# A change to a kernel

A Trainium2 kernel in Tile. Each change is traced through the code before it is run; then its result is given, and at the end why.

## The inputs

From the reference program:

~~~python
kernel_name = 'mk_prb_d1_jaxref_r8_fd708a'
_drawn_inputs = setup_inputs
def setup_inputs(seed: int=0):
    np.random.seed(seed)
    _w = jnp.asarray
    def _L0_attn_setup():
        import jax, jax.numpy as jnp
        import numpy as np
        N_HEADS = 16
        LOCAL_WINDOW = 64
        ROPE_BASE = 10000.0
        def _rotate_half(x):
            x1 = x[..., 0::2]
            x2 = x[..., 1::2]
            return jnp.stack((-x2, x1), axis=-1).reshape(x.shape)
        def _rope_cache(T, hd, dtype):
            half = hd // 2
            inv_freq = 1.0 / ROPE_BASE ** (jnp.arange(half, dtype=dtype) / half)
            t = jnp.arange(T, dtype=dtype)
            freqs = t[:, None] * inv_freq[None, :]
            cos = jnp.repeat(jnp.cos(freqs), 2, axis=-1)
            sin = jnp.repeat(jnp.sin(freqs), 2, axis=-1)
            return (cos, sin)
        key = jax.random.key(seed)
        k1, k2, k3, k4 = jax.random.split(key, 4)
        B, T, C = (2, 256, 128)
        x = jax.random.normal(k1, (B, T, C), dtype=jnp.float32)
        Wqkv = jax.random.normal(k2, (3 * C, C), dtype=jnp.float32) * 0.02
        Wproj = jax.random.normal(k3, (C, C), dtype=jnp.float32) * 0.02
        bproj = jax.random.normal(k4, (C,), dtype=jnp.float32) * 0.02
        return {'x': x, 'Wqkv': Wqkv, 'Wproj': Wproj, 'bproj': bproj}
    _L0_attn_in = _L0_attn_setup()
    def _L0_ffn_setup():
        import jax, jax.numpy as jnp
        import numpy as np
        NUM_EXPERTS = 8
        TOP_K = 2
        D = 128
        H = 4 * D
        B, S = (4, 256)
        key = jax.random.key(seed)
        ks = jax.random.split(key, 8)
        s = 0.02
        return {'x': jax.random.normal(ks[0], (B, S, D), dtype=jnp.float32), 'gate_w': jax.random.normal(ks[1], (NUM_EXPERTS, D), dtype=jnp.float32) * s, 'gate_b': jnp.zeros((NUM_EXPERTS,), dtype=jnp.float32), 'w1': jax.random.normal(ks[2], (NUM_EXPERTS, D, H), dtype=jnp.float32) * s, 'b1': jnp.zeros((NUM_EXPERTS, H), dtype=jnp.float32), 'w2': jax.random.normal(ks[3], (NUM_EXPERTS, H, D), dtype=jnp.float32) * s, 'b2': jnp.zeros((NUM_EXPERTS, D), dtype=jnp.float32)}
    _L0_ffn_in = _L0_ffn_setup()
    _d = {'L0_attn_x': _L0_attn_in['x'], 'L0_attn_Wqkv': _L0_attn_in['Wqkv'], 'L0_attn_Wproj': _L0_attn_in['Wproj'], 'L0_attn_bproj': _L0_attn_in['bproj'], 'L0_ffn_gate_w': _L0_ffn_in['gate_w'], 'L0_ffn_gate_b': _L0_ffn_in['gate_b'], 'L0_ffn_w1': _L0_ffn_in['w1'], 'L0_ffn_b1': _L0_ffn_in['b1'], 'L0_ffn_w2': _L0_ffn_in['w2'], 'L0_ffn_b2': _L0_ffn_in['b2']}
    _x0 = _d['L0_attn_x']
    _d['L0_attn_x'] = jax.random.normal(jax.random.fold_in(jax.random.key(seed), 1), (32, 256, 128), dtype=_x0.dtype)
    del _x0
    return _d
def setup_inputs(seed=0):
    import zlib
    import numpy as np
    out = dict(_drawn_inputs(seed))
    spreads = {'L0_ffn_gate_b': (0.0, 0.1), 'L0_ffn_b1': (0.0, 0.48), 'L0_ffn_b2': (0.0, 0.1)}
    factors = {'L0_attn_Wqkv': 6.39, 'L0_attn_Wproj': 6.27, 'L0_attn_bproj': 2.773}
    for name, (base, spread) in spreads.items():
        noise = np.random.default_rng([zlib.crc32(name.encode()), seed]).standard_normal(out[name].shape)
        drawn = base * np.exp(spread * noise) if base else spread * noise
        out[name] = jnp.asarray(drawn.astype(out[name].dtype))
    for name, factor in factors.items():
        out[name] = (out[name] * factor).astype(out[name].dtype)
    return out
~~~

## The kernel

This version passes the check below. Parts that the changes do not touch are left out, as marked.

~~~python
import math
from contextlib import ExitStack
import numpy as np
import concourse.bass as bass
import concourse.tile as tile
from concourse import mybir
from concourse.masks import make_identity
from concourse._compat import with_exitstack
F32 = mybir.dt.float32
I32 = mybir.dt.int32
BF16 = mybir.dt.bfloat16
AF = mybir.ActivationFunctionType
ALU = mybir.AluOpType
AX = mybir.AxisListType
PSUM = bass.MemoryType.PSUM
P = 128
NH = 16
HD = 8
WIN = 64
T = 256
NE = 8
EPS = 1e-5
ROPE_BASE = 10000.0
NEG = -1.0e30
TB = 512
# ... lines 26 to 31 stand in the diff
C_MK = 256
C_PICK = 448
C_COS = 704
C_SIN = 960
# ... lines 36 to 45 stand in the diff
    c = np.zeros((P, C_ALL), f)
    p = np.arange(P)
    e = np.arange(NE)
    c[:, C_PRE : C_PRE + P] = p[:, None] < p[None, :]
    c[:, C_TIE : C_TIE + NE] = NE - e
# ... lines 51 to 57 stand in the diff
    c[:, C_MQ : C_MQ + 2 * HB] = np.where(ok & (k >= HB), f(0), f(NEG))
    c[:, C_MQ + 2 * HB : C_MQ + 4 * HB] = np.where(ok, f(0), f(NEG))
    q = np.arange(HB)[None, :]
    c[:, C_MK : C_MK + HB] = np.where(q >= r, f(0), f(NEG))
    c[:, C_MK + HB : C_MK + 2 * HB] = np.where(q <= r, f(0), f(NEG))
    c[:, C_MK + 2 * HB : C_MK + 3 * HB] = NEG
    for i in range(4):
        at = C_PICK + HB * i
        c[:HB, at : at + HB] = np.eye(HB, dtype=f)
        c[HB + 3 * i : HB + 3 * i + 3, at : at + HB] = 1
    half = HD // 2
# ... lines 69 to 75 stand in the diff
    ctx: ExitStack,
    tc: tile.TileContext,
    x: bass.AP,
    wqkv: bass.AP,
    wproj: bass.AP,
    bproj: bass.AP,
    gate_w: bass.AP,
    gate_b: bass.AP,
    w1: bass.AP,
    b1: bass.AP,
    w2: bass.AP,
    b2: bass.AP,
    cst: bass.AP,
    zero: bass.AP,
    out: bass.AP,
):
    nc = tc.nc
    B, _, D = x.shape
    H = w1.shape[2]
# ... lines 95 to 100 stand in the diff
    def kept(name, shape, dtype=F32):
        return keep.tile(shape, dtype, tag=name, name=name)
    EN = mybir.EngineType
    ctx.enter_context(
        tc.manual_schedule(engines={EN.PE, EN.DVE, EN.Activation, EN.SP, EN.Pool})
    )
    pools = ExitStack()
    def pool(name, bufs, **kw):
        return pools.enter_context(tc.tile_pool(name=name, bufs=bufs, **kw))
    fixed, work = pool("fixed", 1), pool("work", 2)
    ps_m, ps_s = pool("ps_m", 2, space=PSUM), pool("ps_s", 1, space=PSUM)
    ps_y = pool("ps_y", 2, space=PSUM)
    early = ExitStack()
    xnp = early.enter_context(tc.tile_pool(name="xnp", bufs=1))
    small = early.enter_context(tc.tile_pool(name="small", bufs=2))
    xns = [xnp.tile([P, NT, ROW], F32, tag=f"xn{u}", name=f"xn{u}") for u in range(NU)]
    raw = ExitStack()
    rawp = raw.enter_context(tc.tile_pool(name="raw", bufs=1))
# ... lines 119 to 126 stand in the diff
        nc.sync.dma_start(
            out=xu, in_=xf[u * TB : (u + 1) * TB, :].rearrange("(n p) d -> p n d", p=P)
# ... lines 129 to 160 stand in the diff
        for t in range(3):
            nc.tensor.transpose(pw[:, t * D : (t + 1) * D], wqkv_n[:, t, :], ident)
        nc.vector.tensor_copy(wT[:, 2, :], pw[:, 2 * D : 3 * D])
        for t in range(2):
# ... lines 165 to 187 stand in the diff
    pick_i = kept("pick_i", [NR, 4, HB], BF16)
    own, nxt, non = (slice(C_MK + HB * n, C_MK + HB * (n + 1)) for n in range(3))
    def masks():
        nc.vector.tensor_copy(
            mq, c[:, C_MQ : C_MQ + 4 * HB].rearrange("p (n k) -> p n k", n=2)
        )
        nc.vector.tensor_copy(unit2[0:HB, :], ident[0:HB, 0:HB])
        nc.vector.tensor_copy(unit2[HB:P, :], ident[HB:P, HB:P])
        nc.vector.tensor_copy(unit, ident)
        nc.vector.tensor_copy(
            pick_i, c[0:NR, C_PICK : C_PICK + 4 * HB].rearrange("p (i k) -> p i k", i=4)
        )
    def norm(u, small, misc):
        st = small.tile([P, NT, 6], F32, tag="st", name=f"st{u}")
        mv = small.tile([P, NT, 2], F32, tag="mv", name=f"mv{u}")
# ... lines 203 to 212 stand in the diff
        xn = xns[u]
        for n in range(NT):
            nc.scalar.activation(
# ... lines 216 to 222 stand in the diff
            nc.tensor.transpose(pt[:, n * P : (n + 1) * P], xn[:, n, 0:D], ident)
        nc.scalar.copy(xnT[u], pt)
        yield
        pg = misc(f"pg{u}")
        for n in range(NT):
            nc.tensor.matmul(
                pg[:, n * NE : (n + 1) * NE], lhsT=xnT[u][:, n * P : (n + 1) * P],
                rhs=gwT, start=True, stop=True,
            )
        nc.vector.tensor_add(
            w_all[:, u * NT : (u + 1) * NT, :],
# ... lines 234 to 334 stand in the diff
        at = C_ROW + 64 * k + NT * u
        nc.gpsimd.tensor_copy(xns[u][:, :, D].bitcast(I32), c[:, at : at + NT])
    def spread_tile(n, k):
        spread.append(
            nc.gpsimd.indirect_dma_start(
                out=xs_d,
                out_offset=bass.IndirectOffsetOnAxis(ap=slot[:, n, k : k + 1], axis=0),
                in_=xns[n // NT][:, n % NT, :],
                in_offset=None,
            )
        )
    def apart(transfers, name):
# ... lines 347 to 349 left out
        for t in transfers:
            tc.declare_no_dep(t, group=name, reason="rows of their own")
    class Attention:
        def __init__(self, us, pools):
            self.us = us
# ... lines 355 to 364 stand in the diff
            nc.gpsimd.memset(vst, 1.0)
            self.vsts.append(vst)
            km = fixed.tile([P, 4, HB + T], F32, tag=f"km{n}", name=f"km{n}")
            nc.gpsimd.memset(km, 0.0)
            self.kms.append(km)
            qm = fixed.tile([P, 4, T], F32, tag=f"qm{n}", name=f"qm{n}")
            nc.gpsimd.memset(qm, 0.0)
            self.qms.append(qm)
        def masks(self, n):
            fixed = self.fixed
            pair = []
# ... lines 376 to 382 stand in the diff
                pair.append(rs)
            self.rss.append(pair)
        def misc(self, name, dtype=F32):
            return self.ps_m.tile(
                [P, 2048 // mybir.dt.size(dtype)], dtype, tag="misc", name=name
            )
        def project(self, u, t):
# ... lines 390 to 403 stand in the diff
            a = self.qk[z // 2, t][:, z % 2, :]
            to = (self.qms, self.kms)[t][z % 3]
            at = HB * t
            for s in range(4):
                nc.sync.dma_start(out=to[s::4, s, at : at + T], in_=a[s::4, :])
        def v(self, z):
            u, t0 = z // 2, z % 2 * T
            pv = self.misc(f"pv{z}")
            for n in range(2):
                nc.tensor.matmul(
                    pv[:, n * P : (n + 1) * P],
                    lhsT=xnT[u][:, t0 + n * P : t0 + (n + 1) * P],
                    rhs=wT[:, 2, :], start=True, stop=True,
                )
            for rows, tiles, frm in (
                (slice(0, P), slice(0, 2), slice(0, 2)),
                (slice(0, HB), slice(2, 3), slice(1, 2)),
                (slice(HB, P), slice(2, 3), slice(0, 1)),
            ):
                flat = self.vsts[z % 3][rows, tiles].rearrange("p n i o k -> p (n i o k)")
                step = flat.ap[-1][0]
                n = tiles.stop - tiles.start
                nc.scalar.copy(
                    bass.AP(
                        tensor=flat.tensor, offset=flat.offset,
                        ap=[flat.ap[0], [64 * step, 4 * n], [48 * step, 2], [step, 16]],
                    ),
                    pv[rows, frm.start * P : frm.stop * P].rearrange(
                        "p (i o k) -> p i o k", o=2, k=16
                    ),
                )
        def high(self, z, m, ip):
            q, km = self.qk[z // 2, 0][:, z % 2, :], self.kms[z % 3]
            ps = self.ps_s.tile([P, 2, 4, P], F32, tag="sh", name=f"sh{z}_{m}{ip}")
            def masks():
                for ii in range(2):
                    half = slice(HB * ii, HB * ii + HB)
                    for h in range(2):
                        which = 0 if m == 0 and h == 0 else 1
                        nc.tensor.matmul(
                            ps[HB * h : HB * h + HB, ii, :, :],
                            lhsT=unit2[half, :],
                            rhs=mq[half, which, :].unsqueeze(1).to_broadcast([HB, 4, 2 * HB]),
                            start=True, stop=False, skip_group_check=True,
                        )
# ... lines 449 to 468 left out
            return masks, scores, drain
        def parts(self, z):
            mx = self.seqs[z]["mx"]
            pc = self.work.tile([P, 2, 4, 4, 3], BF16, tag="pc", name=f"pc{z}")
            at = [pc[:, :, :, :, n].rearrange("p m s i -> p m i s") for n in range(3)]
            rest = self.work.tile([P, 2, 4, 4], F32, tag="rest", name=f"rest{z}")
# ... lines 475 to 493 left out
        def less(self, z, n, ip):
            k, qm, rs = self.qk[z // 2, 1][:, z % 2, :], self.qms[z % 3], self.rss[z % 2]
            ps = self.ps_s.tile([P, 2, 4, P], F32, tag="sl", name=f"sl{z}_{n}{ip}")
            def masks():
                for ii in range(2):
                    for e in range(2):
                        nc.tensor.matmul(
                            ps[HB * e : HB * e + HB, ii, :, :],
                            lhsT=pick_i[:, 2 * ip + ii, :],
                            rhs=rs[e][:, :, n * P : (n + 1) * P],
                            start=True, stop=False, skip_group_check=True,
                        )
# ... lines 506 to 518 left out
            def drain():
                pr = self.work.tile([P, 2, 4, P], F32, tag="pr", name=f"pr{z}_{n}{ip}", bufs=3)
                nc.scalar.activation(pr, ps, AF.Exp, scale=1.0 / math.sqrt(HD))
                self.seqs[z]["pr", n, ip] = pr
            return masks, scores, drain
# ... lines 524 to 542 left out
        def divide(self, z):
            flat = self.seqs[z]["yt"].rearrange("p s n k -> p (s n k)")
# ... lines 545 to 562 left out
        def end(self, z):
            u, b, yT = z // 2, z % 2, self.seqs.pop(z)["yT"]
            po = self.misc(f"pj{z}")
            for n in range(2):
                nc.tensor.matmul(
                    po[:, n * D : (n + 1) * D], lhsT=yT[:, n * P : (n + 1) * P], rhs=wpT,
                    start=True, stop=True,
                )
            self.ended.add(z)
            xb = xs[u][:, 2 * b : 2 * b + 2, :]
            nc.vector.tensor_add(xb, po[:, 0 : 2 * D].rearrange("p (n d) -> p n d", d=D), xb)
            self.past.append(xb[0:1, 0, 0:1])
        def run(self, beside):
            us = self.us
            first, stop = 2 * us[0], 2 * us[-1] + 2
            for z in range(first, stop + 4):
                def live(y):
                    return first <= y < stop
                for r in range(4):
                    hi = self.high(z, r // 2, r % 2) if live(z) else None
# ... lines 583 to 589 stand in the diff
                        going = [g for g in going if next(g, going) is not going]
# ... lines 591 to 597 stand in the diff
                            self.parts_rows(z - 1)
# ... lines 599 to 611 stand in the diff
                        if live(z):
                            self.alone(z, 0)
# ... lines 614 to 638 stand in the diff
            tc.tile_pool(name="wt", bufs=5) as wt,
            tc.tile_pool(name="hid", bufs=2) as hid,
# ... lines 641 to 650 stand in the diff
                z = wt.tile([P, NHC, D], F32, tag="w2", name=f"w2_{b}")
                nc.sync.dma_start(
# ... lines 653 to 659 stand in the diff
                for n in range(2):
                    nc.tensor.transpose(pt[:, n * P : (n + 1) * P], x[:, n, 0:D], ident)
                xT = io.tile([P, BT], F32, tag="xT", name=f"xgT{b}")
                nc.vector.tensor_copy(xT, pt)
                at = io.tile([P, 2], I32, tag="at", name=f"at{b}", bufs=4)
                nc.vector.tensor_copy(at, x[:, :, D].bitcast(I32))
                return xT, at
            def up(b, xT, a):
                h = hid.tile([P, NHC, BT], F32, tag="h", name=f"h{b}")
                for k, tag in ((0, "sh"), (2, "sl")):
                    ph = ps_s.tile([P, 2, 4, P], F32, tag=tag, name=f"ph{b}_{k}").rearrange(
                        "p o s t -> p (o s t)"
                    )
                    for j in range(2):
                        nc.tensor.matmul(
                            ph[:, j * BT : (j + 1) * BT],
                            lhsT=a[:, (k + j) * P : (k + j + 1) * P], rhs=xT,
                            start=True, stop=True,
                        )
# ... lines 679 to 685 stand in the diff
                po = ps_y.tile([P, 4, P], F32, tag="y", name=f"po{b}").rearrange(
                    "p s t -> p (s t)"
                )[:, 0 : 2 * D].rearrange("p (n d) -> p n d", n=2)
                for n in range(2):
                    for k in range(NHC):
                        nc.tensor.matmul(
                            po[:, n, :], lhsT=h[:, k, n * P : (n + 1) * P], rhs=z[:, k, :],
                            start=(k == 0), stop=(k == NHC - 1),
                        )
                y = io.tile([P, 2, D], F32, tag="y", name=f"yg{b}", bufs=4)
                nc.vector.tensor_add(y, po, bias.unsqueeze(1).to_broadcast([P, 2, D]))
                for n in range(2):
                    returned.append(
                        nc.gpsimd.indirect_dma_start(
                            out=ys_d,
                            out_offset=bass.IndirectOffsetOnAxis(ap=at[:, n : n + 1], axis=0),
                            in_=y[:, n, :],
                            in_offset=None,
                        )
# ... lines 705 to 710 stand in the diff
                now, to = xT, at
                if b + 1 < NB:
                    xT, at = turn(b + 1, ahead[0][0])
                h = up(b, now, a)
                if last is not None:
                    down(*last)
                if b + 4 < NB:
                    ahead.append(load(b + 4))
                last = (b, h, z, bias, to)
            down(*last)
    late = ExitStack()
    def collect(fin):
        def rows(u):
            y = fin.tile([P, 2, NT, D], F32, tag="yc", name=f"yc{u}", bufs=3)
            for k in range(2):
                at = k * B * T + u * TB
# ... lines 727 to 732 left out
        for u in range(NU):
# ... lines 734 to 739 left out
            for j in range(0, NT, 2):
                for i in (j, j + 1):
                    for k in range(2):
                        nc.scalar.mul(y[:, k, i, :], y[:, k, i, :], wts[:, u * NT + i, k : k + 1])
                two = slice(j, j + 2)
                nc.gpsimd.tensor_add(r[:, two, :], y[:, 0, two, :], xs[u][:, two, :])
                nc.gpsimd.tensor_add(r[:, two, :], y[:, 1, two, :], r[:, two, :])
                yield
            nc.sync.dma_start(
# ... lines 749 to 801 stand in the diff
    late.close()
    pools.close()
_INS = [
    "L0_attn_x", "L0_attn_Wqkv", "L0_attn_Wproj", "L0_attn_bproj", "L0_ffn_gate_w",
# ... lines 806 to 808 left out
def kernel(**inputs):
# ... lines 810 to 816 left out
    for name, a in given.items():
        arrays[f"in_{name}_dram"] = a
        args.append(
            nc.dram_tensor(
# ... lines 821 to 823 left out
    for i, (shape, dtype) in enumerate(_OUTS):
        dt = mybir.dt.from_np(np.dtype(dtype))
        args.append(nc.dram_tensor(f"out_{i}_dram", shape, dt, kind="ExternalOutput").ap())
# ... lines 827 to 830 left out
~~~

## The check

Each version is built for the chip and then run in the instruction-level simulator with its race detector on. The run must end, and the outputs must be finite and agree with the reference within bounds. A version can fail by a data race, a semaphore race, a deadlock, NaN or inf, wrong values, a read of memory that it has not written, or a refusal by the build. The simulator fills memory that was never written with NaN and refuses most reads of bytes that still belong to an earlier tile. Tile gives a tile its slot at its first write; tiles of one tag take their slots in the order in which the code first writes them, while other ready work may be reordered; a deadlock over slots is found when the kernel is built.

## Change 1, to the kernel above

~~~diff
--- before.py
+++ after.py
@@ -26,6 +26,8 @@
 NT = TB // P
 BT = 256
 NB = 71
+ER = 8192 + BT
+NG = 4
 HB = 64
 NR = HB + 12
 C_MQ = 0
@@ -36,10 +38,12 @@
 C_PRE = 1216
 C_TIE = 1344
 C_NUM = 1352
-C_BLK = 1360
+C_BASE = 1360
+C_RUN = C_BASE + NE
+C_BLK = C_RUN + 17 * NE
 C_ROW = C_BLK + NB
 C_VOID = C_ROW + 128
-C_ALL = C_VOID + 8
+C_ALL = C_VOID + 30
 ROW = 129
 def constants():
     f = np.float32
@@ -51,7 +55,10 @@
     c[:, C_NUM : C_NUM + NE] = e
     c[:, C_BLK : C_BLK + NB] = np.arange(NB)
     c[:, C_ROW : C_ROW + 128] = p[:, None] + P * np.arange(128)[None, :]
-    c[:, C_VOID : C_VOID + 8] = 2 * 8192 + 8 * p[:, None] + np.arange(8)[None, :]
+    c[:, C_BASE : C_BASE + NE] = ER * e
+    c[:, C_RUN : C_RUN + 17 * NE] = np.arange(17 * NE) % 17 > 0
+    v = np.arange(30)[None, :]
+    c[:, C_VOID : C_VOID + 30] = 2 * 8192 + BT * (v // 2) + 2 * p[:, None] + v % 2
     r = (p % HB)[:, None]
     k = np.arange(2 * HB)[None, :]
     ok = (k >= r) & (k <= r + WIN)
@@ -69,7 +76,7 @@
     inv = f(1.0) / f(ROPE_BASE) ** (np.arange(half, dtype=f) / f(half))
     freq = np.arange(T, dtype=f)[None, :] * inv[p % 32 // 8][:, None]
     c[:, C_COS : C_COS + T] = np.cos(freq)
-    c[:, C_SIN : C_SIN + T] = np.sin(freq)
+    c[:, C_SIN : C_SIN + T] = np.sin(freq) * np.where(p % 8 < 4, f(-1), f(1))[:, None]
     return c, np.zeros((P, 2 * P), f)
 @with_exitstack
 def tile_layer(
@@ -95,6 +102,8 @@
     NHC = H // P
     NU = B * T // TB
     NN = NU * NT
+    GN = NN // NG
+    NI = NB - 2 * B * T // BT
     xf = x.rearrange("b t d -> (b t) d")
     of = out.rearrange("b t d -> (b t) d")
     keep = ctx.enter_context(tc.tile_pool(name="keep", bufs=1))
@@ -119,8 +128,17 @@
     ident = kept("ident", [P, P])
     make_identity(nc, ident)
     c = kept("c", [P, C_ALL])
-    nc.scalar.dma_start(out=c, in_=cst)
     wqkv_n = rawp.tile([P, 3, D], F32, tag="wqkv_n", name="wqkv_n")
+    gw_n = rawp.tile([NE, D], F32, tag="gw_n", name="gw_n")
+    wproj_n = rawp.tile([P, D], F32, tag="wproj_n", name="wproj_n")
+    gb = kept("gb", [P, NE])
+    b1_n = kept("b1_n", [NE, H])
+    b2_n = rawp.tile([NE, D], F32, tag="b2_n", name="b2_n")
+    bp_n = rawp.tile([NE, D], F32, tag="bp_n", name="bp_n")
+    nc.scalar.dma_start(out=gw_n, in_=gate_w)
+    nc.scalar.dma_start(out=gb, in_=gate_b.partition_broadcast(P))
+    nc.scalar.dma_start(out=bp_n, in_=bproj.partition_broadcast(NE))
+    nc.scalar.dma_start(out=b2_n, in_=b2)
     xs = []
     for u in range(NU):
         xu = kept(f"x{u}", [P, NT, D])
@@ -129,32 +147,29 @@
         )
         if u == 0:
             nc.sync.dma_start(out=wqkv_n, in_=wqkv.rearrange("(t p) c -> p t c", p=P))
+            nc.sync.dma_start(out=c, in_=cst)
+        if u == 1:
+            nc.sync.dma_start(out=wproj_n, in_=wproj)
+            nc.sync.dma_start(out=b1_n, in_=b1)
         xs.append(xu)
-    gw_n = rawp.tile([NE, D], F32, tag="gw_n", name="gw_n")
-    nc.scalar.dma_start(out=gw_n, in_=gate_w)
-    gb = kept("gb", [P, NE])
-    nc.scalar.dma_start(out=gb, in_=gate_b.partition_broadcast(P))
-    bproj_b = kept("bproj_b", [P, D])
-    nc.scalar.dma_start(out=bproj_b, in_=bproj.partition_broadcast(P))
-    wproj_n = rawp.tile([P, D], F32, tag="wproj_n", name="wproj_n")
-    nc.scalar.dma_start(out=wproj_n, in_=wproj)
-    b1_n = rawp.tile([NE * NHC, P], F32, tag="b1_n", name="b1_n")
-    nc.scalar.dma_start(out=b1_n, in_=b1.rearrange("e (c p) -> (e c) p", p=P))
-    xs_d = tc.dram_tile([(NB + 1) * BT, ROW], F32, name="xs_d")
-    ys_d = tc.dram_tile([2 * B * T + (NB + 1) * BT, D], F32, name="ys_d")
+    xs_d = tc.dram_tile([NE * ER + NI * BT, ROW], F32, name="xs_d")
+    ys_d = tc.dram_tile([2 * B * T + (NE + NI) * BT, D], F32, name="ys_d")
+    b2_d = tc.dram_tile([NE, D], F32, name="b2_d")
     cos = c[:, C_COS : C_COS + T].unsqueeze(1).to_broadcast([P, 2, T])
     sin = c[:, C_SIN : C_SIN + T].unsqueeze(1).to_broadcast([P, 2, T])
     wT = kept("wT", [P, 3, D])
-    wrT = kept("wrT", [P, 2, D])
     gwT = kept("gwT", [P, NE])
     wpT = kept("wpT", [P, D])
-    b1T = kept("b1T", [P, NE * NHC])
     nhalf = kept("nhalf", [P, NT])
     w_all = kept("w_all", [P, NN, NE])
     wts = kept("wts", [P, NN, 2])
+    top = kept("top", [P, 2, NN])
     slot = kept("slot", [P, NN, 2], I32)
-    exps = kept("exps", [1, NB], I32)
-    b1_b = kept("b1_b", [P, NB, NHC])
+    run = kept("run", [P, NE, GN + 1])
+    ends = kept("ends", [1, NE], I32)
+    exps = kept("exps", [1, 2, NB], I32)
+    b1_b = kept("b1_b", [P, NHC, NB])
+    ones = kept("ones", [P, P])
     xnT = [kept(f"xnT{u}", [P, TB]) for u in range(NU)]
     def weights(misc):
         pw = misc("pw")
@@ -165,23 +180,18 @@
             natural = pw[:, t * D : (t + 1) * D].rearrange(
                 "p (i s d) -> p i d s", i=4, s=4
             )
-            pairs = wT[:, t, :].rearrange("p (i m two s) -> p i m two s", i=4, m=4, two=2)
-            rpairs = wrT[:, t, :].rearrange("p (i m two s) -> p i m two s", i=4, m=4, two=2)
             nc.vector.tensor_copy(
                 wT[:, t, :].rearrange("p (i d s) -> p i d s", i=4, d=HD), natural
             )
-            nc.vector.tensor_scalar_mul(rpairs[:, :, :, 0, :], pairs[:, :, :, 1, :], -1.0)
-            nc.vector.tensor_copy(rpairs[:, :, :, 1, :], pairs[:, :, :, 0, :])
         pw2 = misc("pw2")
         nc.tensor.matmul(pw2[:, 0:NE], lhsT=gw_n, rhs=ident[0:NE, 0:NE], start=True, stop=True)
         nc.vector.tensor_copy(gwT, pw2[:, 0:NE])
+    def weights_late(misc):
         pw3 = misc("pw3")
         nc.tensor.transpose(pw3[:, 0:D], wproj_n, ident)
         nc.vector.tensor_copy(wpT, pw3[:, 0:D])
-        pw4 = misc("pw4")
-        n1 = NE * NHC
-        nc.tensor.matmul(pw4[:, 0:n1], lhsT=b1_n, rhs=ident[0:n1, 0:n1], start=True, stop=True)
-        nc.vector.tensor_copy(b1T, pw4[:, 0:n1])
+        nc.vector.tensor_add(b2_n, b2_n, bp_n)
+        nc.sync.dma_start(out=b2_d[:, :], in_=b2_n)
     mq = kept("mq", [P, 2, 2 * HB], BF16)
     unit = kept("unit", [P, P], BF16)
     unit2 = kept("unit2", [P, HB], BF16)
@@ -203,10 +213,12 @@
         for n in range(NT):
             nc.vector.bn_stats(st[:, n, :], xs[u][:, n, :])
             nc.vector.bn_aggr(mv[:, n, :], st[:, n, :])
+            if n == 1:
+                yield
         ve = small.tile([P, NT], F32, tag="ve", name=f"ve{u}")
         nc.vector.tensor_scalar_add(ve, mv[:, :, 1], EPS)
         rstd = small.tile([P, NT], F32, tag="rstd", name=f"rstd{u}")
-        nc.gpsimd.tensor_tensor(rstd, ve, nhalf, ALU.pow)
+        att.then(lambda: nc.gpsimd.tensor_tensor(rstd, ve, nhalf, ALU.pow))
         yield
         off = small.tile([P, NT], F32, tag="off", name=f"off{u}")
         nc.vector.scalar_tensor_tensor(off, mv[:, :, 0], -1.0, rstd, ALU.mult, ALU.mult)
@@ -216,7 +228,6 @@
                 xn[:, n, 0:D], xs[u][:, n, :], AF.Identity,
                 bias=off[:, n : n + 1], scale=rstd[:, n : n + 1],
             )
-        nc.gpsimd.tensor_add(xs[u], xs[u], bproj_b.unsqueeze(1).to_broadcast([P, NT, D]))
         yield
         pt = misc(f"pt{u}")
         for n in range(NT):
@@ -234,101 +245,126 @@
             pg[:, 0 : NT * NE].rearrange("p (n e) -> p n e", e=NE),
             gb.unsqueeze(1).to_broadcast([P, NT, NE]),
         )
-    def route(rt, misc):
+    def route(g, rt, misc):
+        tiles = slice(g * GN, (g + 1) * GN)
+        def temp(name, shape, dtype=F32):
+            return rt.tile(shape, dtype, tag=name, name=f"{name}_{g}")
+        def wide(a):
+            return a.unsqueeze(2).to_broadcast([P, GN, NE])
+        def highest(w, k):
+            m = top[:, k, tiles]
+            nc.vector.tensor_reduce(m, w, AX.X, ALU.max)
+            oh = temp(f"oh{k}", [P, GN, NE])
+            nc.vector.tensor_tensor(oh, w, wide(m), ALU.is_equal)
+            nc.vector.tensor_mul(
+                oh, oh, c[:, C_TIE : C_TIE + NE].unsqueeze(1).to_broadcast([P, GN, NE])
+            )
+            yield
+            t = temp("t", [P, GN])
+            nc.vector.tensor_reduce(t, oh, AX.X, ALU.max)
+            nc.vector.tensor_tensor(oh, oh, wide(t), ALU.is_equal)
+            return oh
+        w = w_all[:, tiles, :]
+        oh0 = yield from highest(w, 0)
+        rest = temp("rest", [P, GN, NE])
+        nc.vector.scalar_tensor_tensor(rest, oh0, NEG, w, ALU.mult, ALU.add)
+        yield
+        oh1 = yield from highest(rest, 1)
+        both = temp("both", [P, GN, NE])
+        nc.vector.tensor_add(both, oh0, oh1)
+        flat = both.rearrange("p n e -> p (n e)")
+        n = GN * NE
+        pre = misc(f"pre{g}")
+        nc.tensor.matmul(
+            pre[:, 0:n], lhsT=c[:, C_PRE : C_PRE + P], rhs=flat, start=True, stop=True
+        )
+        nc.tensor.matmul(pre[:, n : 2 * n], lhsT=ones, rhs=flat, start=True, stop=True)
+        tot = temp("tot", [P, NE, GN + 1])
+        nc.scalar.copy(
+            tot[:, :, 1:], pre[:, n : 2 * n].rearrange("p (n e) -> p e n", e=NE)
+        )
+        nc.scalar.copy(
+            tot[:, :, 0], run[:, :, GN] if g else c[:, C_BASE : C_BASE + NE]
+        )
+        yield
+        nc.vector.tensor_tensor_scan(
+            run.rearrange("p e n -> p (e n)"), c[:, C_RUN : C_RUN + NE * (GN + 1)],
+            tot.rearrange("p e n -> p (e n)"), 0.0, ALU.mult, ALU.add,
+        )
+        row = temp("row", [P, GN, NE])
+        nc.vector.tensor_add(
+            row, pre[:, 0:n].rearrange("p (n e) -> p n e", e=NE),
+            run[:, :, 0:GN].rearrange("p e n -> p n e"),
+        )
+        for k, oh in enumerate((oh0, oh1)):
+            if k:
+                yield
+            nc.vector.tensor_mul(oh, oh, row)
+            with nc.allow_low_precision(reason="whole numbers"):
+                nc.vector.tensor_reduce(slot[:, tiles, k], oh, AX.X, ALU.add)
+    def blocks(rt, misc):
         def temp(name, shape, dtype=F32):
             return rt.tile(shape, dtype, tag=name, name=name)
-        def wide(a):
-            return a.unsqueeze(2).to_broadcast([P, NN, NE])
-        def col(at, n=NE):
-            return c[:, at : at + n].unsqueeze(1).to_broadcast([P, NN, n])
-        def highest(w, name):
-            m = temp(f"m{name}", [P, NN])
-            nc.vector.tensor_reduce(m, w, AX.X, ALU.max)
-            oh = temp(f"oh{name}", [P, NN, NE])
-            nc.vector.tensor_tensor(oh, w, wide(m), ALU.is_equal)
-            yield
-            nc.vector.tensor_mul(oh, oh, col(C_TIE))
-            t = temp("t", [P, NN])
-            nc.vector.tensor_reduce(t, oh, AX.X, ALU.max)
-            yield
-            nc.vector.tensor_tensor(oh, oh, wide(t), ALU.is_equal)
-            return m, oh
-        m0, oh0 = yield from highest(w_all, "0")
-        rest = temp("rest", [P, NN, NE])
-        nc.vector.scalar_tensor_tensor(rest, oh0, NEG, w_all, ALU.mult, ALU.add)
-        m1, oh1 = yield from highest(rest, "1")
-        ex = m1
-        nc.vector.tensor_sub(ex, m1, m0)
+        after, base = run[:, :, GN], c[:, C_BASE : C_BASE + NE]
+        nc.vector.tensor_copy(ends, after[0:1, :])
+        nb_i = temp("nb_i", [P, NE], I32)
+        nc.vector.scalar_tensor_tensor(nb_i, after, float(BT - 1), base, ALU.add, ALU.subtract)
+        nc.vector.tensor_single_scalar(
+            nb_i, nb_i, BT.bit_length() - 1, ALU.arith_shift_right
+        )
+        nb = temp("nb", [P, NE])
+        nc.vector.tensor_copy(nb, nb_i)
+        f = temp("f", [P, 3, NE])
+        nc.vector.tensor_tensor_scan(f[:, 1, :], ones[:, 0:NE], nb, 0.0, ALU.mult, ALU.add)
+        nc.vector.tensor_sub(f[:, 0, :], f[:, 1, :], nb)
+        yield
+        idle = NE * ER - (NB - NI) * BT
+        nc.vector.scalar_tensor_tensor(
+            f[:, 2, :], f[:, 0, :], -float(BT), base, ALU.mult, ALU.add
+        )
+        nc.vector.tensor_scalar_add(f[:, 2, :], f[:, 2, :], -float(idle))
+        pf = misc("pf")
+        for k in range(3):
+            nc.tensor.matmul(
+                pf[0:NE, k : k + 1], lhsT=f[:, k, :], rhs=ident[:, 0:1], start=True, stop=True
+            )
+        fT = temp("fT", [NE, 4])
+        nc.vector.tensor_copy(fT[:, 0:3], pf[0:NE, 0:3])
+        blk = c[0:NE, C_BLK : C_BLK + NB]
+        oh = temp("ohb", [NE, NB])
+        nc.vector.tensor_scalar(oh, blk, fT[:, 0:1], None, ALU.is_ge)
+        nc.vector.scalar_tensor_tensor(oh, blk, fT[:, 1:2], oh, ALU.is_lt, ALU.mult)
+        yield
+        pb = misc("pb")
+        num = temp("num", [NE, 1])
+        nc.tensor.matmul(
+            pf[0:NE, 4:5], lhsT=c[:, C_NUM : C_NUM + NE], rhs=ident[:, 0:1], start=True, stop=True
+        )
+        nc.vector.tensor_copy(num, pf[0:NE, 4:5])
+        for k, a in enumerate((num, fT[:, 2:3])):
+            nc.tensor.matmul(
+                pf[0:1, 8 + k * NB : 8 + (k + 1) * NB], lhsT=a, rhs=oh, start=True, stop=True
+            )
+        for k in range(NHC):
+            nc.tensor.matmul(
+                pb[:, k * NB : (k + 1) * NB], lhsT=b1_n[:, k * P : (k + 1) * P], rhs=oh,
+                start=True, stop=True,
+            )
+        nc.scalar.copy(b1_b.rearrange("p k b -> p (k b)"), pb[:, 0 : NHC * NB])
+        yield
+        nc.vector.tensor_copy(exps[:, 0, :], pf[0:1, 8 : 8 + NB])
+        at = temp("at", [1, NB])
+        nc.vector.tensor_scalar(
+            at, c[0:1, C_BLK : C_BLK + NB], float(BT), float(idle), ALU.mult, ALU.add
+        )
+        nc.vector.tensor_add(exps[:, 1, :], at, pf[0:1, 8 + NB : 8 + 2 * NB])
+        ex, den = temp("ex", [P, NN]), temp("den", [P, NN])
+        nc.vector.tensor_sub(ex, top[:, 1, :], top[:, 0, :])
         nc.scalar.activation(ex, ex, AF.Exp)
-        den = temp("t", [P, NN])
+        yield
         nc.vector.tensor_scalar_add(den, ex, 1.0)
         nc.vector.reciprocal(wts[:, :, 0], den)
         nc.vector.tensor_mul(wts[:, :, 1], wts[:, :, 0], ex)
-        yield
-        both = temp("both", [P, NN, NE])
-        nc.vector.tensor_add(both, oh0, oh1)
-        ones = temp("ones", [P, P])
-        nc.gpsimd.memset(ones, 1.0)
-        flat = both.rearrange("p n e -> p (n e)")
-        pre = misc("pre")
-        nc.tensor.matmul(pre, lhsT=c[:, C_PRE : C_PRE + P], rhs=flat, start=True, stop=True)
-        tot = misc("tot")
-        nc.tensor.matmul(tot, lhsT=ones, rhs=flat, start=True, stop=True)
-        row = temp("rest", [P, NN, NE])
-        nc.scalar.copy(row.rearrange("p n e -> p (n e)"), pre)
-        nc.scalar.copy(flat, tot)
-        tot = both
-        incl = temp("incl", [P, NN, NE])
-        for e in range(NE):
-            if e % 4 == 0:
-                yield
-            nc.vector.tensor_tensor_scan(
-                incl[:, :, e], ones[:, 0:NN], tot[:, :, e], 0.0, ALU.mult, ALU.add
-            )
-        yield
-        count = incl[:, NN - 1, :]
-        nb_i = temp("nb_i", [P, NE], I32)
-        nc.vector.tensor_scalar_add(nb_i, count, float(BT - 1))
-        nc.vector.tensor_single_scalar(
-            nb_i, nb_i, BT.bit_length() - 1, ALU.arith_shift_right
-        )
-        nb = temp("nb", [P, NE])
-        nc.vector.tensor_copy(nb, nb_i)
-        upto = temp("upto", [P, NE])
-        nc.vector.tensor_tensor_scan(upto, ones[:, 0:NE], nb, 0.0, ALU.mult, ALU.add)
-        first = temp("first", [P, NE])
-        nc.vector.tensor_sub(first, upto, nb)
-        yield
-        nc.vector.tensor_add(row, incl, row)
-        nc.vector.tensor_sub(row, row, tot)
-        nc.vector.scalar_tensor_tensor(
-            row, first.unsqueeze(1).to_broadcast([P, NN, NE]), float(BT), row, ALU.mult, ALU.add
-        )
-        at = temp("at", [P, NN, 2])
-        for k, oh in enumerate((oh0, oh1)):
-            yield
-            nc.vector.tensor_mul(oh, oh, row)
-            nc.vector.tensor_reduce(at[:, :, k], oh, AX.X, ALU.add)
-        nc.vector.tensor_copy(slot, at)
-        def blocks(a):
-            return a.unsqueeze(1).to_broadcast([P, NB, NE])
-        blk = c[:, C_BLK : C_BLK + NB].unsqueeze(2).to_broadcast([P, NB, NE])
-        yield
-        ohb = temp("ohb", [P, NB, NE])
-        past = temp("past", [P, NB, NE])
-        nc.vector.tensor_tensor(ohb, blk, blocks(first), ALU.is_ge)
-        nc.vector.tensor_tensor(past, blk, blocks(upto), ALU.is_lt)
-        nc.vector.tensor_mul(ohb, ohb, past)
-        yield
-        num = temp("num", [P, NB])
-        nc.vector.tensor_mul(past, ohb, blocks(c[:, C_NUM : C_NUM + NE]))
-        nc.vector.tensor_reduce(num, past, AX.X, ALU.add)
-        nc.vector.tensor_copy(exps, num[0:1, :])
-        b1e = b1T.rearrange("p (o e k) -> p o k e", o=1, e=NE)
-        for k in range(NHC):
-            yield
-            nc.vector.tensor_mul(past, ohb, b1e[:, :, k, :].to_broadcast([P, NB, NE]))
-            nc.vector.tensor_reduce(b1_b[:, :, k], past, AX.X, ALU.add)
     spread, returned = [], []
     gap = kept("gap", [1, 1])
     def numbers(u, k):
@@ -355,10 +391,17 @@
             self.work, self.ps_m, self.ps_y, self.ps_s, fixed = pools
             self.fixed = fixed
             self.vsts, self.kms, self.qms, self.rss = [], [], [], []
-            self.qk = {}
+            self.qk, self.half = {}, {}
             self.seqs = {}
             self.ended = set()
+            self.later = []
             self.past = []
+        def then(self, work):
+            self.later.append(work)
+        def flush(self):
+            for work in self.later:
+                work()
+            self.later.clear()
         def clear(self, n):
             fixed = self.fixed
             vst = fixed.tile([P, 3, 4, 2, 32], F32, tag=f"vst{n}", name=f"vst{n}")
@@ -376,7 +419,7 @@
             for o, kinds in enumerate(((own, nxt, own, nxt), (non, own, nxt, own))):
                 rs = fixed.tile([NR, 4, T], BF16, tag=f"rs{n}{o}", name=f"rs{n}{o}")
                 for j, kind in enumerate(kinds):
-                    nc.vector.tensor_copy(
+                    nc.scalar.copy(
                         rs[0:HB, :, j * HB : (j + 1) * HB],
                         c[0:HB, kind].unsqueeze(1).to_broadcast([HB, 4, HB]),
                     )
@@ -390,14 +433,22 @@
             name = "qk"[t]
             a = self.misc(f"p{name}{u}")
             nc.tensor.matmul(a, lhsT=wT[:, t, :], rhs=xnT[u], start=True, stop=True)
-            b = self.misc(f"pr{name}{u}")
-            nc.tensor.matmul(b, lhsT=wrT[:, t, :], rhs=xnT[u], start=True, stop=True)
+            rb = self.work.tile([P, 2, T], F32, tag="rot", name=f"rot{name}{u}")
+            nc.vector.stream_shuffle(
+                rb.rearrange("p b t -> p (b t)"), a, [n ^ 4 for n in range(32)]
+            )
+            self.then(lambda: nc.gpsimd.tensor_mul(rb, rb, sin))
+            self.half[u, t] = a, rb
+        def turn(self, u, t):
+            name = "qk"[t]
+            a, rb = self.half[u, t]
             ra = self.work.tile(
                 [P, 2, T], F32, tag=f"{name}T", name=f"{name}T{u}", bufs=2 + t
             )
             nc.vector.tensor_mul(ra, a.rearrange("p (b t) -> p b t", t=T), cos)
-            rb = self.work.tile([P, 2, T], F32, tag="rot", name=f"rot{name}{u}")
-            nc.vector.tensor_mul(rb, b.rearrange("p (b t) -> p b t", t=T), sin)
+            self.half[u, t] = ra, rb
+        def sum(self, u, t):
+            ra, rb = self.half.pop((u, t))
             nc.vector.tensor_add(ra, ra, rb)
             self.qk[u, t] = ra
         def alone(self, z, t):
@@ -583,7 +634,7 @@
                     lz, ln = (z - 2, 1) if r < 2 else (z - 1, 0)
                     lo = self.less(lz, ln, 1 - r % 2) if live(lz) else None
                     both = [w for w in (hi, lo) if w is not None]
-                    for w in both:
+                    for w in reversed(both):
                         w[0]()
                     going = [w[1]() for w in both]
                     while going:
@@ -591,7 +642,11 @@
                     for w in both:
                         w[2]()
                     u = z // 2 + 1
+                    more = live(z) and u in us
                     if r == 0:
+                        if z % 2 and more:
+                            self.sum(u, 0)
+                            self.turn(u, 1)
                         if live(z - 2):
                             self.values(z - 2, 0)
                         if live(z - 1):
@@ -599,13 +654,20 @@
                     if r == 1:
                         if live(z):
                             self.v(z)
-                        if live(z - 3):
-                            self.end(z - 3)
-                        if z % 2 == 1 and live(z) and u in us:
+                        if z % 2:
+                            if more:
+                                self.sum(u, 1)
+                            if live(z - 3):
+                                self.end(z - 3)
+                        elif more and z:
                             self.project(u, 0)
+                            self.turn(u, 0)
                         if live(z) and live(z + 1):
                             self.alone(z + 1, 1)
                     if r == 2:
+                        if z == 0:
+                            self.project(u, 0)
+                            self.turn(u, 0)
                         if live(z - 2):
                             self.values(z - 2, 1)
                             self.divide(z - 2)
@@ -614,25 +676,38 @@
                     if r == 3:
                         if live(z):
                             self.parts(z)
-                        if z % 2 == 0 and live(z) and u in us:
-                            self.project(u, 1)
+                        if z % 2 == 0:
+                            if live(z - 3):
+                                self.end(z - 3)
+                            if more:
+                                self.project(u, 1)
                     next(beside, None)
+                    self.flush()
                     self.past.clear()
             for _ in beside:
                 pass
     att = Attention(list(range(NU)), (work, ps_m, ps_y, ps_s, fixed))
     misc = att.misc
     nc.gpsimd.memset(nhalf, -0.5)
-    att.clear(0)
+    for n in range(3):
+        att.clear(n)
+    nc.gpsimd.memset(ones, 1.0)
     for n, _ in enumerate(norm(0, small, misc)):
-        if n == 0:
+        att.flush()
+        if n == 1:
             weights(misc)
-    att.project(0, 1)
-    att.alone(0, 1)
-    att.project(0, 0)
-    masks()
-    att.clear(1)
-    att.clear(2)
+        if n == 2:
+            masks()
+        if n == 3:
+            for t in (1, 0):
+                att.project(0, t)
+                att.flush()
+                if t == 0:
+                    att.sum(0, 1)
+                    att.alone(0, 1)
+                att.turn(0, t)
+            att.sum(0, 0)
+    weights_late(misc)
     raw.close()
     def experts():
         with (
@@ -641,10 +716,13 @@
             tc.tile_pool(name="io", bufs=2) as io,
         ):
             def load(b):
-                e = nc.sync.value_load(exps[0:1, b : b + 1], min_val=0, max_val=NE - 1)
+                e = nc.sync.value_load(exps[0:1, 0, b : b + 1], min_val=0, max_val=NE - 1)
+                r = nc.sync.value_load(
+                    exps[0:1, 1, b : b + 1], min_val=0, max_val=NE * ER + (NI - 1) * BT
+                )
                 x = wt.tile([P, 2, ROW], F32, tag="xg", name=f"xg{b}")
                 nc.sync.dma_start(
-                    out=x, in_=xs_d[b * BT : (b + 1) * BT, :].rearrange("(p n) d -> p n d", n=2)
+                    out=x, in_=xs_d[bass.ds(r, BT), :].rearrange("(p n) d -> p n d", n=2)
                 )
                 a = wt.tile([P, H], F32, tag="w1", name=f"w1_{b}")
                 nc.sync.dma_start(out=a, in_=w1[bass.ds(e, 1), :, :].rearrange("o d h -> (o d) h"))
@@ -653,7 +731,7 @@
                     out=z, in_=w2[bass.ds(e, 1), :, :].rearrange("o (k p) d -> p (o k) d", p=P)
                 )
                 bias = wt.tile([P, D], F32, tag="b2", name=f"b2_{b}")
-                nc.sync.dma_start(out=bias, in_=b2[bass.ds(e, 1), :].to_broadcast([P, D]))
+                nc.sync.dma_start(out=bias, in_=b2_d[bass.ds(e, 1), :].to_broadcast([P, D]))
                 return x, a, z, bias
             def turn(b, x):
                 pt = misc(f"pxg{b}")[:, 0:BT]
@@ -679,7 +757,7 @@
                     for j in range(2):
                         nc.scalar.activation(
                             h[:, k + j, :], ph[:, j * BT : (j + 1) * BT], AF.Gelu,
-                            bias=b1_b[:, b, k + j : k + j + 1],
+                            bias=b1_b[:, k + j, b : b + 1],
                         )
                 return h
             def down(b, h, z, bias, at):
@@ -705,6 +783,8 @@
                     )
                     nc.gpsimd.memset(gap, 0.0)
             ahead = [load(b) for b in range(4)]
+            yield
+            yield
             (xT, at), last = turn(0, ahead[0][0]), None
             for b in range(NB):
                 x, a, z, bias = ahead.pop(0)
@@ -749,53 +829,84 @@
                 out=of[u * TB : (u + 1) * TB, :].rearrange("(n p) d -> p n d", p=P), in_=r
             )
     def beside():
-        filled = early.enter_context(ExitStack())
-        pool = filled.enter_context(tc.tile_pool(name="void", bufs=1))
-        voids = [pool.tile([P, 8, ROW], F32, tag=f"void{n}", name=f"void{n}") for n in range(2)]
-        for void in voids:
-            nc.gpsimd.memset(void, 0.0)
+        rt = early.enter_context(tc.tile_pool(name="rt", bufs=1))
+        void = rt.tile([P, NE, 2, ROW], F32, tag="void", name="void")
+        nc.gpsimd.memset(void, 0.0)
+        def fill(first, n):
+            at = C_VOID + 2 * first
+            nc.gpsimd.tensor_copy(
+                void[:, 0:n, :, D].bitcast(I32),
+                c[:, at : at + 2 * n].rearrange("p (n k) -> p n k", k=2),
+            )
+        due = {u: u - 1 if u < 4 else 6 + 15 * (u - 4) // 4 for u in range(1, NU)}
+        done, slots = [0], []
+        def norms():
+            going = []
+            for now in range(NN * 4):
+                if now in (2, 5):
+                    att.masks(now // 5)
+                for u in [u for u, at in due.items() if at == now]:
+                    numbers(u, 0)
+                    going.append((u, norm(u, small, misc)))
+                    if u < 4:
+                        next(going[-1][1])
+                still = []
+                for u, g in going:
+                    if next(g, g) is g:
+                        done.append(u)
+                    else:
+                        still.append((u, g))
+                going = still
+                yield
+                if len(done) == NU:
+                    return
+        def routes():
+            for g in range(NG):
+                while not all(u in done for u in range(NU // NG * g, NU // NG * (g + 1))):
+                    yield
+                yield from route(g, rt, misc)
+                slots.append(g)
+                yield
+            yield from blocks(rt, misc)
+        def scatters():
+            for g in range(NG):
+                while g not in slots:
+                    yield
+                for n in range(2 * GN):
+                    k, tile_ = n // GN, g * GN + n % GN
+                    if k and n % NT == 0:
+                        numbers(tile_ // NT, 1)
+                    nc.gpsimd.tensor_copy(gap, att.past[0] if n % 2 == 0 else att.past[-1])
+                    spread_tile(tile_, k)
+                    if n % 2:
+                        yield
         numbers(0, 0)
-        going = []
-        rows = 0
-        for u in range(1, NU):
-            going.append(norm(u, small, misc))
-            going = [g for g in going if next(g, going) is not going]
-            numbers(u, 0)
-            if u == 3:
-                att.masks(0)
-            if u == 6:
-                att.masks(1)
-            for _ in range(2):
-                if u > 1 and rows < (NB + 1) * BT:
-                    void = voids[rows // (8 * P) % 2]
-                    nc.gpsimd.tensor_scalar_add(
-                        void[:, :, D].bitcast(I32), c[:, C_VOID : C_VOID + 8], float(rows)
-                    )
-                    nc.sync.dma_start(
-                        out=xs_d[rows : rows + 8 * P, :].rearrange("(p n) d -> p (n d)", n=8),
-                        in_=void.rearrange("p n d -> p (n d)"),
-                    )
-                    rows += 8 * P
+        rows = NE * ER
+        fill(NE, NI)
+        spread.append(
+            nc.sync.dma_start(
+                out=xs_d[rows : rows + NI * BT, :].rearrange("(j p n) d -> p j n d", p=P, n=2),
+                in_=void[:, 0:NI],
+            )
+        )
+        lanes = [scatters(), norms(), routes()]
+        while lanes:
+            lanes = [lane for lane in lanes if next(lane, lane) is not lane]
             yield
-        assert rows == (NB + 1) * BT
-        filled.close()
-        rt = early.enter_context(tc.tile_pool(name="rt", bufs=1))
-        while going:
-            going = [g for g in going if next(g, going) is not going]
-            yield
-        for n, _ in enumerate(route(rt, misc)):
-            if n % 2:
-                yield
-        for n in range(2 * NN):
-            if n >= NN and n % NT == 0:
-                numbers(n // NT - NU, 1)
-            nc.gpsimd.tensor_copy(gap, att.past[0] if n % 2 == 0 else att.past[-1])
-            spread_tile(n % NN, n // NN)
-            if n % 2:
-                yield
+        fill(0, NE)
+        for e in range(NE):
+            end = nc.sync.value_load(
+                ends[0:1, e : e + 1], min_val=ER * e, max_val=ER * (e + 1) - BT
+            )
+            spread.append(
+                nc.sync.dma_start(
+                    out=xs_d[bass.ds(end, BT), :].rearrange("(p n) d -> p n d", n=2),
+                    in_=void[:, e],
+                )
+            )
         apart(spread, "spread")
         early.close()
-        experts()
+        yield from experts()
         apart(returned, "returned")
         yield from collect(late.enter_context(tc.tile_pool(name="fin", bufs=1)))
     att.run(beside())
~~~

### Trace

1. Hunks in order.
 - Constants: `ER` = 8448, `NG` = 4, new columns `C_BASE`, `C_RUN`, and 30 void columns. The sign is folded into `C_SIN`.
 - `NI` = 71 - 64 = 7, `GN` = 64 / 4 = 16.
 - Loads are regrouped; `b2_d` is a new DRAM tile; `xs_d` has 8·8448 + 7·256 rows.
 - `weights` loses `wrT` and `b1T`; `weights_late` adds bproj to b2.
 - `norm` gains a yield and defers its pow through `att.then`.
 - `route` works per group of 16 tiles; `blocks` is new, with PSUM tiles `pf` and `pb` under tag "misc".
 - `project` is split into `project`, `turn` and `sum`; `stream_shuffle` replaces the second matmul.
 - `run` places these at new (z, r) positions and calls `flush` after `beside`.
 - The prologue is reordered; `load` reads two registers; `beside` becomes three lanes plus fills at `ends`.

2. Rows. Scatter slots for expert e begin at 8448·e, because `tot[:, :, 0]` is the base and `C_RUN` is 0 at each 17th column, which restarts the scan. The largest count is 8192, so a 256-row fill at `ends` stays within 8448. An active block reads BT·(b - first) + base: `at` carries idle, and `f[:, 2, :]` subtracts it. With b = 70 idle, the row is 67584 + 6·256, the start of the last block of `xs_d`. Every row read up to ceil(count/256)·256 is either a scatter row or a fill row.

3. Void numbers. Column v gives 16384 + 256·(v//2) + 2p + v%2. `fill(NE, NI)` takes v = 16..29 and `fill(0, NE)` takes 0..15. The largest is 16384 + 15·256 - 1, and `ys_d` has 16384 + 15·256 rows. Each number is distinct and in range.

4. Is `rstd` read before the deferred pow is emitted? In the prologue `att.flush()` heads each body, ahead of the next resumption. In `run`, `self.flush()` follows `next(beside, None)`. For u < 4 the extra `next` reaches only the n == 1 yield, and the second reaches the yield after `att.then`; the `off` line comes one trip later. The write is always emitted first.

5. Rotation. Channels of a 32-row group are ordered d·4 + s after the rearrangement, so a pair differs in bit 2 and `n ^ 4` swaps partners. `p % 8 < 4` gives the minus sign to the first of each pair, matching the removed `wrT`. The shuffle stays within 32 partitions and reads PSUM on VectorE, which is an allowed reader; GpSimd then multiplies only SBUF `rb`.

6. PSUM capacity. `ps_m` has 2 one-bank slots, `ps_s` has "sh" and "sl" at 2·4·128·4 = 4096 bytes, two banks each, and `ps_y` has 2. That is 8 banks of 8, so "misc" has exactly two slots. Any moment with two live misc tiles and a third first write must be examined.

7. Long-lived misc tiles now exist. `project(u, 1)` stores `self.half[u, t] = a, rb`, and `a` is last read by `turn(u, 1)`. It is created at even z, r == 3, and `turn` runs at odd z, r == 0. `pre` in `route` lives across one yield. `pf` in `blocks` lives across two yields: written before "oh", written again beside `pb`, read at `exps`.

8. Trip numbering. `next(beside, None)` runs once per r, so trip = 4z + r, and the first call already runs one pass of the lanes with now = 0. `project(u, 1)` falls on trips 8m + 3 for z = 2m ≤ 28: 3, 11, 19, ..., 51, 59, .... Each is emitted before that trip's `beside`.

9. Norm completions. A norm has four yields and finishes on its fifth resumption. For u = 1, 2, 3 (double start at 0, 1, 2) that is trips 3, 4, 5. For u ≥ 4, due = 6 + 15(u-4)//4: u = 7 at 17, 11 at 32, 15 at 6 + 41 = 47. These finish at 21, 36 and 51. Groups 0 to 3 therefore start routing at 5, 21, 36 and 51, since `routes` is stepped after `norms` in the same trip.

10. Does `pre` collide with a held k tile? A route has yields after the first mask, `rest`, the second mask, `tot`, and before k = 1. `pre` is written on trip s + 3 and last read on s + 4: 8/9, 24/25, 39/40, 54/55. None is 8m + 3. On trip 9 the printed order has `pv`, then the q tile, then `pt`, each released before the next, with one slot free. No clash from `pre`.

11. Does `pf` collide? Group 3 with s = 51: `tot` at 54, k = 0 at 55, k = 1 and `slots.append(g)` at 56, followed by `yield`. `blocks` starts at 57 and stops at its first yield without a misc tile. Trip 58 writes `pf` and yields after "oh". Trip 59 reaches `pb = misc("pb")`.

12. Trip 59 is z = 14, r = 3. There `more` holds (u = 8 in us), so `self.project(u, 1)` takes the slot that `pf` left free. `pf` is still live, because trip 60 reads `pf[0:1, 8 : 8 + NB]`. The k tile is still live, because its last reader `turn(8, 1)` is at z = 15, r = 0, trip 60. The first write of `pb`, the matmul with `lhsT=b1_n[...]`, needs a third slot where there are two.

13. Can either holder be released while that matmul waits? The kernel enters `tc.manual_schedule` with PE, DVE, Activation, SP and Pool, so each engine keeps the code's order. PE stands at the `pb` matmul. In trip 60 the mask and score matmuls of `high(15, 0, 0)` come after it on PE. `w[2]()` for `high` precedes `self.turn(u, 1)`. The body of that drain is left out, though it must read the scores out of PSUM, and `parts` later uses its `mx`, which points to a VectorE maximum. VectorE then waits on PE before reaching `turn`, so the k tile is never freed.

14. The release of `pf` is no easier: its `exps` reads are emitted in trip 60's `beside`, behind `turn` on the same VectorE queue. Both releases lie behind work that waits for the blocked matmul. The cycle is `pb` slot → PE → `high` drain → VectorE → `turn` / `exps` → slot. It depends on code order and fixed loop counts, not on data or timing.

15. Remaining places. In the prologue, `pk0` is read by `turn(0, 1)` before `pq0` is, and `pg` comes after both, so two slots suffice. `fill(0, NE)` rewrites `void` columns after the idle DMA reads them, an ordinary tracked dependency. `b2_d` is written in `weights_late`, before `load` reads it. In `pf`, later `start=True` matmuls clear only bits, as the Trainium skill's PSUM page states, so earlier columns keep their data.

16. Weighing. The row arithmetic, rotation, deferred pow and fills close. The slot cycle at trip 59 is met on every schedule that keeps the manual order; the one unseen link is the engine of `high`'s drain. The forecast is a deadlock over the two "misc" slots, found when the kernel is built.

Verdict before the run: it deadlocks (chance of passing: 10 in 100).

### Result

The version deadlocked.

~~~text
DeadlockException: Deadlock detected!
Tile pb_3697 (needed by I-3703, InstMatmult from kernel.py::349) is waiting for a slot of tag 'misc' of pool 'ps_m' (bufs=2); all of that tag's slots are held by pf_3645, pk8_3685.
If the tiles on a line above must be live at the same time, raise bufs= for their tag or give some of them another tag.
  line 938, in kernel: with _tile.TileContext(nc) as tc:
~~~

## Trying a fix

Step 12 found this: `pb_3697` is refused because `pf_3645` and `pk8_3685` hold both `misc` slots (bufs=2). The repair must remove the third demand: `pf` ends at column 150, and `NHC * NB` = 284 more columns fit its 512-column bank.

~~~diff
--- before.py
+++ after.py
@@ -336,5 +336,5 @@
         nc.vector.scalar_tensor_tensor(oh, blk, fT[:, 1:2], oh, ALU.is_lt, ALU.mult)
         yield
-        pb = misc("pb")
+        pb = pf[:, 8 + 2 * NB : 8 + (2 + NHC) * NB]
         num = temp("num", [NE, 1])
         nc.tensor.matmul(
~~~

`pb` becomes columns 150 to 433 of `pf`, so `blocks` holds one slot and the k tile the other until `turn(8, 1)`. The `start=True` matmuls use disjoint columns and keep data already there. In trip 60 `parts_rows` follows `turn`; if it takes misc tiles in left-out lines, it likely needs one at a time. The `experts` part, never reached by the scheduler, may hide a second fault. Chance of passing: 77 in 100.

The patched version read memory that it had not written, or went out of bounds.

~~~text
RuntimeError: Attempt to read data for sbuf tensor xnT1_172 (id: 61) accessed memory that's uninitialized
~~~

### A second try, on top of the first

The slot deadlock is gone, and a second fault that it hid now shows: a read of `xnT1` before its write. `norm(1, small, misc)` starts at `due` 0 with two resumptions in trip 0, which reach the yield after the pow. Trip 1 writes `xn`; only the `beside` of trip 2 emits `nc.scalar.copy(xnT[u], pt)`. The change's `if z == 0:` at r == 2 emits `self.project(u, 0)` for u = 1 ahead of that `beside`, so no dependency makes its matmul wait. A repair must emit that projection after the copy. Trip 3, just before `project(1, 1)`, is the first such place and leaves the norms alone; `sum(1, 0)` still follows in trip 4. Other projections are safe: `project(2, 0)` is on trip 9 after a copy on trip 3, and u = 15 has 113 after 50.

~~~diff
--- before.py
+++ after.py
@@ -666,7 +666,4 @@
                             self.alone(z + 1, 1)
                     if r == 2:
-                        if z == 0:
-                            self.project(u, 0)
-                            self.turn(u, 0)
                         if live(z - 2):
                             self.values(z - 2, 1)
@@ -681,4 +678,7 @@
                                 self.end(z - 3)
                             if more:
+                                if z == 0:
+                                    self.project(u, 0)
+                                    self.turn(u, 0)
                                 self.project(u, 1)
                     next(beside, None)
~~~

Both projections of u = 1 now follow the trip 2 copy, so the matmuls wait for written `xnT1`. `turn(1, 0)` frees its misc slot before trip 3's `pt2` needs one, the two "rot" tiles fit two slots, and `flush` emits both products before the sums in trip 4. The run stopped early, so wrong values or a race in the scatter and expert parts may remain; the row arithmetic recounts correctly. Chance of passing: 77 in 100.

The patched version passed the check.

The pass confirms both repairs together: one `pf` bank holds `pb`'s columns, and `project(1, 0)` follows the copy into `xnT[1]`; the move alone was not tested, and nothing ran on a chip. The patch cures both faults. It gives up issuing that projection in trip 2 and separate banks in `blocks`. The second try puts both sums in trip 4, but `sum(1, 1)` stands at odd z, `r == 1`, in trip 5; the products still come first. Nor is the place just before `project(1, 1)` the first after the copy, since any line after trip 2's `next(beside, None)` follows it. The k tile still spans two trips, `pre` one yield and `pf` two, safe by trip counts alone; `turn(u, 1)` in the trip of `project(u, 1)` would release the k tile's bank sooner.

## Why change 1 failed

Two rules decide it. As the message says, a tile's first write waits while every slot of its tag is held; it is a deadlock when no holder can be released until that write has run. Before the change, the printed projections read their misc banks where they were written, and `route` copied `pre` and `tot` out before its next yield.

The second rule concerns the order in which the code emits its instructions: a read emitted before the write has no earlier write to wait for, so Tile adds no dependency that holds the read back. The change emits a projection from the attention loop while the norm that feeds it is still advanced by `beside` at the end of each trip. Before the change, `project(u, 0)` stood at odd z, r == 1, so that of u = 1 came in trip 5, and `project(1, 1)` in trip 3.

On a chip. The build stops while the instructions are being ordered, so no program exists and nothing reaches a chip.

The trace in hindsight. Steps 11 to 13 decided the first failure and hold: `pf`, the k tile of u = 8 and `pb` meet in trip 59. Step 13 rested on the left-out drain of `high`; the deadlock agrees, but no message prints that link. The trace missed the second fault, which the first one hid. Step 8 follows `project(u, 1)` alone, and step 4 asks about emission order for `rstd` alone. Step 9's finish of norm 1 in trip 3 puts its copy in trip 2's `beside`, behind that trip's `project(1, 0)`; step 15 did not make the comparison. The row arithmetic, rotation and fills, not settled by the failures, ran in the patched version, and its outputs agreed with the reference.

To carry over. When a change splits work over loop trips, count trips twice: to where tiles still held fill every slot of a tag at another first write that their release has to wait for, and to where each consumer is emitted against its producer, the first iteration included.
